# A change to a kernel

A Trainium2 kernel in raw Bass. Each change is traced through the code before it is run; then its result is given, and at the end why.

## The inputs

The reference program's inputs, by name, type and shape:

~~~text
L0_attn_x: float32 [8, 512, 256]
L0_attn_sf_w: float32 [256, 256]
L0_attn_sf_b: float32 [256]
L0_attn_mask: float32 [256, 256]
L0_attn_wq: float32 [256, 256]
L0_attn_bq: float32 [256]
L0_attn_wk: float32 [256, 256]
L0_attn_bk: float32 [256]
L0_attn_wv: float32 [256, 256]
L0_attn_bv: float32 [256]
L0_attn_wo: float32 [256, 256]
L0_attn_bo: float32 [256]
L0_attn_ff1_w: float32 [1024, 256]
L0_attn_ff1_b: float32 [1024]
L0_attn_ff2_w: float32 [256, 1024]
L0_attn_ff2_b: float32 [256]
L0_attn_g1: float32 [256]
L0_attn_b1: float32 [256]
L0_attn_g2: float32 [256]
L0_attn_b2: float32 [256]
L0_attn_g3: float32 [256]
L0_attn_b3: float32 [256]
L0_ffn_centroids: float32 [8, 256]
L0_ffn_ln_g: float32 [8, 256]
L0_ffn_ln_b: float32 [8, 256]
L0_ffn_w1: float32 [8, 1024, 256]
L0_ffn_b1: float32 [8, 1024]
L0_ffn_w2: float32 [8, 256, 1024]
L0_ffn_b2: float32 [8, 256]
~~~

## The kernel

This version passes the check below. Parts that the changes do not touch are left out, as marked.

~~~python
from contextlib import ExitStack
import concourse.bass as bass
from concourse import mybir
ALU = mybir.AluOpType
ACT = mybir.ActivationFunctionType
AX = mybir.AxisListType
F32 = mybir.dt.float32
BF16 = mybir.dt.bfloat16
I32 = mybir.dt.int32
U32 = mybir.dt.uint32
P = 128
NB, S, H = 8, 512, 256
NT = S // P
KD = H // P
NH, D = 16, 16
FF = 4 * H
FM = FF // P
NG = 4
NE = 8
N_TOK = NB * S
N_SLOT = (N_TOK + NE * (P - 1)) // P
XW = H + 4
EPS = 1e-5
UN = 3
assert N_SLOT % UN == 0
C_G1, C_B1, C_G2, C_B2, C_G3, C_B3, C_BQ, C_BK, C_F1B, C_ME, C_MO = 0, 2, 4, 6, 8, 10, 12, 14, 16, 24, 25
NCOL = 26
NCON = 2 * P + S + 2 * NT * NE + NT
NSLC = NE * 32 + NE * NE + N_SLOT * NE + N_SLOT
E_G, E_B, E_B1, E_B2 = 0, 2, 4, 12
EW = 12 + H
class Signal:
    def __init__(self, sem, per, step=1, ahead=0):
        self.sem, self.per, self.step, self.ahead = sem, per, step, ahead
    def inc(self, ins):
        return ins.then_inc(self.sem, self.step)
    def wait(self, eng, rnd, k=None):
        k = self.per if k is None else k
        value = rnd * (self.per * self.step) + (k + self.ahead) * self.step
        if isinstance(value, int) and value <= 0:
            return
        eng.wait_ge(self.sem, value)
class Chain:
    def __init__(self, eng, sem, per, ahead=0):
        self.eng, self.sem, self.per, self.k, self.ahead = eng, sem, per, 0, ahead
    def begin(self, rnd):
        self.rnd, self.k = rnd, self.ahead
    def link(self, ins):
        self.k += 1
        ins.then_inc(self.sem, 1)
        self.eng.wait_ge(self.sem, self.rnd * self.per + self.k)
    def end(self):
        assert self.k == self.per + self.ahead, (self.k, self.per)
def build(nc, x, sfw, sfm, wq, wk, wv, wo, ff1, ff2, cent, rows, cols, consts, slotc, w1, w2, epack, out):
    xs_dram = nc.dram_tensor("token_store", (N_TOK + P, XW), F32, kind="Internal").ap()
    table = nc.dram_tensor("slot_table", ((NE + 1) * N_TOK, 1), I32, kind="Internal").ap()
    ctx = ExitStack()
    with ctx:
        def sb(name, shape, dt=F32, stack=ctx):
            return stack.enter_context(nc.sbuf_tensor(name, shape, dt))
        def signal(name, per, step=1, ahead=0):
            return Signal(ctx.enter_context(nc.semaphore(name)), per, step, ahead)
        ps = ctx.enter_context(nc.psum_tensor("ps", [P, 8, 512], F32))
# ... lines 64 to 99 left out
def phase_1(nc, stack, signal, sb_, ps, g):
    def sb(name, shape, dt=F32):
        return sb_(name, shape, dt, stack)
    con, slc, nhalf, ident, tri_u, causal = g["con"], g["slc"], g["nhalf"], g["ident"], g["tri_u"], g["causal"]
    x, xs_dram, table = g["x"], g["xs_dram"], g["table"]
# ... lines 105 to 109 left out
    woT = sb("woT", [P, KD, H])
    ff1T = sb("ff1T", [P, KD, FF])
    ff2T = sb("ff2T", [P, FM, H])
    centT = sb("centT", [P, KD, NE])
    rowb = sb("rowb", [P, 4, H])
    col = sb("col", [P, NCOL])
    triu_b = sb("triu_b", [P, P], BF16)
    ones_b = sb("ones_b", [P, P], BF16)
    padid = sb("padid", [P, (NE + 1) * N_TOK // P], I32)
    zrow = sb("zrow", [P, XW])
    parts, at = {}, 0
    for name, size in (("xin", NT * H), ("xkf", NT * H), ("x1", NT * H), ("xh", NT * H), ("xT", KD * S), ("qT", KD * S),
                       ("kT", KD * 2 * S), ("vA", NT * NH * 32), ("att", 2 * 4 * S), ("num", S), ("ctxt", NT * H)):
        parts[name] = g["arena"][:, at:at + size]
        at += size
    assert at <= NE * FM * H
    def tiles(name):
        return parts[name].rearrange("p (t h) -> p t h", h=H)
    xin = tiles("xin")
    xkf = tiles("xkf")
    x1 = tiles("x1")
    xh = tiles("xh")
    ctxt = tiles("ctxt")
    xT = parts["xT"].rearrange("p (k s) -> p k s", k=KD)
    qT = parts["qT"].rearrange("p (k s) -> p k s", k=KD)
    kT = parts["kT"].rearrange("p (k g s) -> p k g s", k=KD, g=2)
    vA = parts["vA"].rearrange("p (t h c) -> p t h c", t=NT, h=NH)
    att = parts["att"].rearrange("p (b f s) -> p b f s", b=2, f=4)
    num = parts["num"]
    x2 = sb("x2", [P, NT, H])
    den = sb("den", [P, NT, 4])
    rden = sb("rden", [P, NT, 4])
    xh3 = sb("xh3", [P, NT, H])
    xT3 = sb("xT3", [P, KD, S])
    hT = sb("hT", [P, FM, S])
    ctxT = hT[:, 0:KD, :]
    sfM = hT[:, 0, :].rearrange("p (k h) -> p k h", k=KD)
    r2 = sb("r2", [P, NT, H])
    x4 = sb("x4", [P, NT, XW])
    x4T = xT3
# ... lines 150 to 160 left out
    cnt, til, end = sb("cnt", [1, NE]), sb("til", [1, NE]), sb("end", [1, NE])
    stats = {w: sb(f"st_{w}", [P, NT, 6]) for w in ("ln1", "ln2", "ln3", "ln4")}
    mv = {w: sb(f"mv_{w}", [P, NT, 2]) for w in stats}
    rstd = {w: sb(f"rs_{w}", [P, NT]) for w in stats}
    s_load, s_load_a, s_load_f = g["s_load"], g["s_load_a"], g["s_load_f"]
    spare, eps4 = g["spare"], g["eps4"]
    s_const = signal("s_const", 2)
    s_fill = signal("s_fill", 3)
    s_x = signal("s_x", 1, 16)
    s_pa = signal("s_pa", 1)
    s_pb = signal("s_pb", 1)
    s_var = {w: signal(f"s_var_{w}", 1) for w in stats}
    s_eps = {w: signal(f"s_eps_{w}", 1) for w in stats}
    s_rs = {w: signal(f"s_rs_{w}", 1) for w in stats}
    s_xh = {w: signal(f"s_xh_{w}", 1) for w in stats}
    s_T = {w: signal(f"s_T_{w}", 2) for w in stats}
    s_Te = {w: signal(f"s_Te_{w}", 1) for w in stats}
    s_Td = {w: signal(f"s_Td_{w}", 1) for w in stats}
    s_sf = signal("s_sf", 2)
    s_x1 = signal("s_x1", 2)
    s_xb2 = signal("s_xb2", 1)
    s_q = signal("s_q", 2)
    s_k = signal("s_k", 2)
    s_v = signal("s_v", 2)
    s_qe = signal("s_qe", 2)
    s_ke = signal("s_ke", 2)
    s_ve = signal("s_ve", 2)
    STEPS = NG * NT
    s_s = signal("s_s", STEPS)
    s_sa = signal("s_sa", STEPS)
    s_sm = signal("s_sm", STEPS)
    s_sd = signal("s_sd", STEPS)
    s_av = signal("s_av", STEPS)
    s_num = signal("s_num", NG)
    s_ct = signal("s_ct", NG)
    s_ctx = signal("s_ctx", NG)
    s_cT = signal("s_cT", 2)
    s_cTa = signal("s_cTa", 1)
    s_cTd = signal("s_cTd", 1)
    s_wo = signal("s_wo", 2)
    s_x2 = signal("s_x2", 2)
    s_r2 = signal("s_r2", 1)
    s_f1 = signal("s_f1", FM)
    s_f1e = signal("s_f1e", FM)
    s_f2 = signal("s_f2", 2)
    s_r3 = signal("s_r3", 2)
    s_af = signal("s_af", 1)
    s_afe = signal("s_afe", 1)
# ... lines 209 to 212 left out
    sem_cm = g["ctx"].enter_context(nc.semaphore("chain_main"))
    sem_cf = g["ctx"].enter_context(nc.semaphore("chain_ffn"))
    sem_cr = g["ctx"].enter_context(nc.semaphore("chain_route"))
    sem_ct = g["ctx"].enter_context(nc.semaphore("chain_table"))
    sem_cp = g["ctx"].enter_context(nc.semaphore("chain_pool"))
    LAST_FILL = 12
    PER_MAIN = 3 + 2 * NG
    PER_FFN = 6 + NT
    PER_RANK = 3
    def row(k):
        return rowb[:, k, :].unsqueeze(1).broadcast_to([P, NT, H])
    def statistics(who, eng, b, w, src, chain):
        if who == "dve":
            for t in range(NT):
                last = eng.bn_stats(stats[w][:, t, :], src[:, t, 0:H])
            chain.link(last)
            eng.tensor_copy(spare[:, 1:2], spare[:, 0:1])
            for t in range(NT):
                last = eng.bn_aggr(mv[w][:, t, :], stats[w][:, t, :])
            s_var[w].inc(last)
        elif who == "pool":
            s_var[w].wait(eng, b)
            s_eps[w].inc(eng.tensor_tensor(rstd[w][:, :], mv[w][:, :, 1], eps4[:, 0:NT], ALU.add))
            s_eps[w].wait(eng, b)
            s_rs[w].inc(eng.tensor_tensor(rstd[w][:, :], rstd[w][:, :], nhalf[:, 0:NT], ALU.pow))
    def normalise(who, eng, b, w, src, dst, ready):
        if who == "dve":
            ready(eng)
            s_rs[w].wait(eng, b)
            for t in range(NT):
                last = eng.tensor_scalar(dst[:, t, 0:H], src[:, t, 0:H], mv[w][:, t, 0:1], rstd[w][:, t:t + 1],
                                         ALU.subtract, ALU.mult)
            s_xh[w].inc(last)
    def transposes(who, eng, b, w, src, dst, banks, gc=None, bc=None, second="act", free=None):
        if who == "pe":
            s_xh[w].wait(eng, b)
            if free:
                free(eng)
            for kd in range(KD):
                for t in range(NT):
                    last = eng.transpose(ps[:, banks[kd], t * P:(t + 1) * P], src[:, t, kd * P:(kd + 1) * P], ident)
                s_T[w].inc(last)
            return
        for kd, owner, sig in ((0, "act", s_Te[w]), (1, second, s_Td[w])):
            if who != owner:
                continue
            s_T[w].wait(eng, b, kd + 1)
            o, i = dst[:, kd, :], ps[:, banks[kd], :]
            if owner == "act":
                if gc is None:
                    sig.inc(eng.activation(o, i, ACT.Copy))
                else:
                    sig.inc(eng.activation(o, i, ACT.Identity, bias=col[:, bc + kd:bc + kd + 1],
                                           scale=col[:, gc + kd:gc + kd + 1]))
            elif gc is None:
                sig.inc(eng.tensor_copy(o, i))
            else:
                sig.inc(eng.tensor_scalar(o, i, col[:, gc + kd:gc + kd + 1], col[:, bc + kd:bc + kd + 1],
                                          ALU.mult, ALU.add))
    def load_x(who, eng, b):
        if who == "sp":
            s_pa.wait(eng, b - 1)
            s_pb.wait(eng, b - 1)
            s_xh["ln1"].wait(eng, b - 1)
            s_x.inc(eng.dma_start(xin[:, :, :], x[bass.ds(b * S, S), :].rearrange("(t p) h -> p t h", p=P)))
    def load_w1(who, eng, b):
        if who == "sp":
            g["s_w1"].inc(eng.dma_start(g["w1_sb"][:, bass.ds(b * (KD * FF), KD * FF)],
                                        g["w1"][bass.ds(b * P, P), :]))
    def pre_a(who, eng, b):
        if who == "pool":
            s_x.wait(eng, b)
            s_xh["ln2"].wait(eng, b - 1)
            s_pa.inc(eng.tensor_tensor(x1[:, :, :], xin[:, :, :], row(0), ALU.add))
    def pre_b(who, eng, b):
        if who == "pool":
            s_r2.wait(eng, b - 1)
            s_pb.inc(eng.tensor_tensor(xkf[:, :, :], xin[:, :, :], row(2), ALU.add))
    def ln1(who, eng, b, chain):
        if who == "dve":
            s_x.wait(eng, b)
        statistics(who, eng, b, "ln1", xin, chain)
        normalise(who, eng, b, "ln1", xin, xh, lambda e: s_T["ln2"].wait(e, b - 1))
    def ln1_T(who, eng, b):
        def free(e):
            s_sa.wait(e, b - 1)
        if who == "act":
            s_v.wait(eng, b - 1)
        transposes(who, eng, b, "ln1", xh, xT, (0, 1), C_G1, C_B1, "act", free)
    def sf(who, eng, b):
        if who == "pe":
            s_Te["ln1"].wait(eng, b)
            s_Td["ln1"].wait(eng, b)
            s_sd.wait(eng, b - 1)
            for t in range(NT):
                for kd in range(KD):
                    last = eng.matmul(ps[:, 2 + t // 2, (t % 2) * H:(t % 2) * H + H], xT[:, kd, t * P:(t + 1) * P],
                                      sfT[:, kd, :], start=kd == 0, stop=kd == KD - 1)
                if t % 2:
                    s_sf.inc(last)
        elif who == "dve":
            s_pa.wait(eng, b)
            for i in range(2):
                s_sf.wait(eng, b, i + 1)
                v = x1[:, 2 * i:2 * i + 2, :]
                s_x1.inc(eng.tensor_tensor(v, ps[:, 2 + i, :].rearrange("p (t h) -> p t h", t=2), v, ALU.add))
            s_x1.wait(eng, b)
    def pre2(who, eng, b):
        if who == "pool":
            s_x1.wait(eng, b)
            s_xh["ln3"].wait(eng, b - 1)
            s_r2.wait(eng, b - 1)
            s_xb2.inc(eng.tensor_tensor(x2[:, :, :], x1[:, :, :], row(1), ALU.add))
    def ln2(who, eng, b, chain):
        statistics(who, eng, b, "ln2", x1, chain)
        normalise(who, eng, b, "ln2", x1, xh, lambda e: s_T["ln1"].wait(e, b))
    def ln2_T(who, eng, b):
        def free(e):
            s_cTa.wait(e, b - 1)
            s_cTd.wait(e, b - 1)
        if who in ("act", "dve"):
            s_sf.wait(eng, b)
        transposes(who, eng, b, "ln2", xh, xT, (0, 1), C_G2, C_B2, "dve", free)
    def queries_keys(who, eng, b):
        if who == "pe":
            if isinstance(b, int) and b == 0:
                s_load_a.wait(eng, 0)
            s_Te["ln2"].wait(eng, b)
            s_Td["ln2"].wait(eng, b)
            for w, b0, sig in ((wqT, 2, s_q), (wkT, 4, s_k)):
                if b0 == 2:
                    s_x1.wait(eng, b)
                else:
                    s_x2.wait(eng, b - 1)
                for m in range(KD):
                    for kd in range(KD):
                        last = eng.matmul(ps[:, b0 + m, :], w[:, kd, m * P:(m + 1) * P], xT[:, kd, :],
                                          start=kd == 0, stop=kd == KD - 1)
                    sig.inc(last)
        elif who == "act":
            s_s.wait(eng, b - 1)
            for m in range(KD):
                s_q.wait(eng, b, m + 1)
                s_qe.inc(eng.activation(qT[:, m, :], ps[:, 2 + m, :], ACT.Identity, bias=col[:, C_BQ + m:C_BQ + m + 1]))
        elif who == "dve":
            s_s.wait(eng, b - 1)
            for m in range(KD):
                s_k.wait(eng, b, m + 1)
                for par, mask in ((0, C_ME), (1, C_MO)):
                    last = eng.tensor_scalar(kT[:, m, par, :], ps[:, 4 + m, :], col[:, C_BK + m:C_BK + m + 1],
                                             col[:, mask:mask + 1], ALU.add, ALU.mult)
                s_ke.inc(last)
    def values(who, eng, b):
        if who == "pe":
            for t in range(NT):
                if t == 2:
                    s_pos.wait(eng, b - 2)
                for kd in range(KD):
                    last = eng.matmul(ps[:, t // 2, (t % 2) * H:(t % 2) * H + H], xT[:, kd, t * P:(t + 1) * P],
                                      wvT[:, kd, :], start=kd == 0, stop=kd == KD - 1)
                if t % 2:
                    s_v.inc(last)
        elif who == "dve":
            s_av.wait(eng, b - 1)
            for i in range(2):
                s_v.wait(eng, b, i + 1)
                for j in range(2):
                    last = eng.tensor_tensor(vA[:, 2 * i + j, :, 0:D],
                                             ps[:, i, j * H:(j + 1) * H].rearrange("p (h d) -> p h d", h=NH),
                                             rowb[:, 3, :].rearrange("p (h d) -> p h d", h=NH), ALU.add)
                s_ve.inc(last)
    def scores(who, eng, b, n):
        gt, gp, kt = n // 8, (n // 4) % 2, n % 4
        q0, w = kt * P, S - kt * P
        buf = n % 2
        if who == "pe":
            if n == 0:
                s_qe.wait(eng, b)
                s_ke.wait(eng, b)
                s_ve.wait(eng, b)
            else:
                s_sa.wait(eng, b, n)
                s_sd.wait(eng, b, n)
            for s in range(4):
                r = slice(32 * s, 32 * s + 32)
                last = eng.matmul(ps[:, s, q0:S], kT[r, gt, gp, q0:q0 + P], qT[r, gt, q0:S], start=True, stop=True)
            s_s.inc(last)
        elif who == "act":
            s_s.wait(eng, b, n + 1)
            s_av.wait(eng, b, n - 1)
            s_sa.inc(eng.activation(att[:, buf, 0:2, q0:S], ps[:, 0:2, q0:S], ACT.Relu))
        elif who == "pool":
            s_sa.wait(eng, b, n + 1)
            v = att[:, buf, 0:2, q0:q0 + P]
            s_sm.inc(eng.tensor_tensor(v, v, causal[:, 0:P].unsqueeze(1).broadcast_to([P, 2, P]), ALU.mult))
        elif who == "dve":
            s_s.wait(eng, b, n + 1)
            s_av.wait(eng, b, n - 1)
            for s in (2, 3):
                last = eng.scalar_tensor_tensor(out=att[:, buf, s, q0:S], in0=ps[:, s, q0:S], scalar=0.0,
                                                in1=causal[:, 0:w], op0=ALU.max, op1=ALU.mult)
            s_sd.inc(last)
    def weigh(who, eng, b, n):
        if who != "pe":
            return
        gt, gp, kt = n // 8, (n // 4) % 2, n % 4
        q0, buf = kt * P, n % 2
        s_sm.wait(eng, b, n + 1)
        s_sd.wait(eng, b, n + 1)
        if n == 0:
            s_ke.wait(eng, b)
        elif kt == 0:
            s_num.wait(eng, b, n // 4)
        for s in range(4):
            head = 8 * gt + 2 * s + gp
            last = eng.matmul(ps[32 * s:32 * s + 32, 4, q0:S], vA[:, kt, head, :], att[:, buf, s, q0:S],
                              start=kt == 0, stop=kt == NT - 1)
        s_av.inc(last)
    def group_out(who, eng, b, grp, chain):
        gt, gp = grp // 2, grp % 2
        if who == "act":
            s_av.wait(eng, b, 4 * grp + 4)
            if grp == 0:
                s_ct.wait(eng, b - 1)
            else:
                s_ct.wait(eng, b, grp)
            s_num.inc(eng.activation(num[:, :], ps[:, 4, :], ACT.Copy))
        elif who == "pe":
            s_num.wait(eng, b, grp + 1)
            if grp:
                s_ctx.wait(eng, b, grp)
            for t in range(NT):
                last = eng.transpose(ps[:, 5, t * P:(t + 1) * P], num[:, t * P:(t + 1) * P], ident)
            s_ct.inc(last)
        elif who == "dve":
            s_ct.wait(eng, b, grp + 1)
            v = ps[:, 5, :].rearrange("p (t s c) -> p t s c", t=NT, s=4)
            chain.link(eng.tensor_scalar(den[:, :, :], v[:, :, :, D], 1e-9, None, ALU.add))
            chain.link(eng.reciprocal(rden[:, :, :], den[:, :, :]))
            if grp == 0:
                s_cT.wait(eng, b - 1)
            o = ctxt[:, :, :].rearrange("p t (g s q d) -> p g q t s d", g=2, s=4, q=2)
            for t in range(NT):
                last = eng.tensor_tensor(o[:, gt, gp, t], v[:, t, :, 0:D],
                                         rden[:, t, :].unsqueeze(2).broadcast_to([P, 4, D]), ALU.mult)
            s_ctx.inc(last)
    def ctx_T(who, eng, b, ffn, next_x):
        if who == "pe":
            s_ctx.wait(eng, b)
            if next_x:
                s_Te["ln1"].wait(eng, b + 1)
                s_Td["ln1"].wait(eng, b + 1)
            else:
                s_sa.wait(eng, b)
            for kd in range(KD):
                for t in range(NT):
                    last = eng.transpose(ps[:, kd, t * P:(t + 1) * P], ctxt[:, t, kd * P:(kd + 1) * P], ident)
                s_cT.inc(last)
        elif who in ("act", "dve"):
            kd = 0 if who == "act" else 1
            s_cT.wait(eng, b, kd + 1)
            if ffn:
                s_f2.wait(eng, b - 1)
            else:
                s_const.wait(eng, 0)
            if who == "act":
                s_cTa.inc(eng.activation(ctxT[:, 0, :], ps[:, 0, :], ACT.Copy))
            else:
                s_cTd.inc(eng.tensor_copy(ctxT[:, 1, :], ps[:, 1, :]))
    def proj_o(who, eng, b):
        if who == "pe":
            s_cTa.wait(eng, b)
            s_cTd.wait(eng, b)
            for t in range(NT):
                for kd in range(KD):
                    last = eng.matmul(ps[:, 4 + t // 2, (t % 2) * H:(t % 2) * H + H], ctxT[:, kd, t * P:(t + 1) * P],
                                      woT[:, kd, :], start=kd == 0, stop=kd == KD - 1)
                if t % 2:
                    s_wo.inc(last)
        elif who == "dve":
            s_xb2.wait(eng, b)
            for i in range(2):
                s_wo.wait(eng, b, i + 1)
                v = x2[:, 2 * i:2 * i + 2, :]
                s_x2.inc(eng.tensor_tensor(v, ps[:, 4 + i, :].rearrange("p (t h) -> p t h", t=2), v, ALU.add))
            s_x2.wait(eng, b)
    def residual2(who, eng, b):
        if who == "pool":
            s_x2.wait(eng, b)
            s_xh["ln4"].wait(eng, b - 1)
            s_r2.inc(eng.tensor_tensor(r2[:, :, :], xkf[:, :, :], x2[:, :, :], ALU.add))
    def ln3(who, eng, b, chain, between):
        statistics(who, eng, b, "ln3", x2, chain)
        between()
        normalise(who, eng, b, "ln3", x2, xh3, lambda e: s_T["ln3"].wait(e, b - 1))
    def ln3_T(who, eng, b):
        def free(e):
            s_afe.wait(e, b - 1)
            s_Td["ln4"].wait(e, b - 1)
        if who in ("act", "dve"):
            s_af.wait(eng, b - 1)
        transposes(who, eng, b, "ln3", xh3, xT3, (6, 7), C_G3, C_B3, "act", free)
    def ffn1(who, eng, b, m):
        if who == "pe":
            if m == 0:
                s_Te["ln3"].wait(eng, b)
                s_Td["ln3"].wait(eng, b)
            if m >= 2:
                s_f1e.wait(eng, b, m - 1)
# ... lines 522 to 524 left out
            s_f1.inc(last)
        elif who == "act":
            s_f1.wait(eng, b, m + 1)
            if m == 0:
                s_f2.wait(eng, b - 1)
                s_wo.wait(eng, b)
            s_f1e.inc(eng.activation(hT[:, m, :], ps[:, 6 + m % 2, :], ACT.Relu,
                                     bias=col[:, C_F1B + m:C_F1B + m + 1]))
    def ffn2(who, eng, b, t, half):
        if who == "pe":
            if t == 0 and half == 0:
                s_f1e.wait(eng, b)
            for m in range(4 * half, 4 * half + 4):
                last = eng.matmul(ps[:, 6 + t // 2, (t % 2) * H:(t % 2) * H + H], hT[:, m, t * P:(t + 1) * P],
                                  ff2T[:, m, :], start=m == 0, stop=m == FM - 1)
            if t % 2 and half:
                s_f2.inc(last)
        elif who == "dve" and t % 2 and half:
            i = t // 2
            s_f2.wait(eng, b, i + 1)
            s_r2.wait(eng, b)
            v = r2[:, 2 * i:2 * i + 2, :]
            s_r3.inc(eng.tensor_tensor(v, ps[:, 6 + i, :].rearrange("p (t h) -> p t h", t=2), v, ALU.add))
            if i:
                s_r3.wait(eng, b)
    def ln4(who, eng, b, chain):
        statistics(who, eng, b, "ln4", r2, chain)
        normalise(who, eng, b, "ln4", r2, x4, lambda e: (s_xstore.wait(e, b - 1), s_T["ln4"].wait(e, b - 1)))
    def ln4_T(who, eng, b):
        def free(e):
            s_r3.wait(e, b)
        transposes(who, eng, b, "ln4", x4, x4T, (6, 7), None, None, "dve", free)
    def affinity(who, eng, b, chain):
        if who == "pe":
            s_Te["ln4"].wait(eng, b)
            s_Td["ln4"].wait(eng, b)
            for t in range(NT):
                for kd in range(KD):
                    last = eng.matmul(ps[:, 6, t * NE:(t + 1) * NE], x4T[:, kd, t * P:(t + 1) * P], centT[:, kd, :],
                                      start=kd == 0, stop=kd == KD - 1)
            s_af.inc(last)
        elif who == "dve":
            s_af.wait(eng, b)
            s_rk.wait(eng, b - 1)
            d8 = g["desc8"].rearrange("p (t e) -> p t e", t=NT)
            s_afe.inc(eng.tensor_copy(aff[:, :, :], ps[:, 6, 0:NT * NE].rearrange("p (t e) -> p t e", t=NT)))
            s_afe.wait(eng, b)
            chain.link(eng.tensor_reduce(x4[:, :, H], aff[:, :, :], AX.X, ALU.max))
            chain.link(eng.tensor_tensor(ohf[:, :, :], aff[:, :, :],
                                         x4[:, :, H].unsqueeze(2).broadcast_to([P, NT, NE]), ALU.is_equal))
            chain.link(eng.tensor_tensor(ohf[:, :, :], ohf[:, :, :], d8, ALU.mult))
            chain.link(eng.tensor_reduce(amax2[:, :], ohf[:, :, :], AX.X, ALU.max))
            chain.link(eng.tensor_copy(cum[:, 0, :], cum[:, NT, :]))
            s_oh.inc(eng.tensor_tensor(oh[:, :, :], ohf[:, :, :],
                                       amax2[:, :].unsqueeze(2).broadcast_to([P, NT, NE]), ALU.is_equal))
            s_oh.wait(eng, b)
            for t in range(NT):
                chain.link(eng.tensor_tensor(cum[:, t + 1, :], cum[:, t, :], oh[:, t, :], ALU.add))
        elif who == "sp":
            s_oh.wait(eng, b)
            s_xstore.inc(eng.dma_start(xs_dram[bass.ds(b * S, S), :].rearrange("(t p) c -> p t c", p=P), x4[:, :, :]))
    def rank(who, eng, b, chain):
        if who == "pe":
            eng.wait_ge(sem_cf, b * PER_FFN + PER_FFN)
# ... lines 589 to 605 left out
    def scatter_ids(who, eng, b):
        if who == "pool":
            for t in range(NT):
                s_scat[t].wait(eng, b - 1)
            s_pos.wait(eng, b)
            eng.tensor_tensor(spare[:, 3:4], spare[:, 2:3], spare[:, 2:3], ALU.add)
            for t in range(NT):
                s_scat[t].inc(eng.indirect_dma_start(
                    out=table, out_offset=bass.IndirectOffsetOnAxis(ap=posi[:, t:t + 1], axis=0),
                    in_=toki[:, t:t + 1], in_offset=None))
    def iteration(who, eng, i, main, ffn, rk, chains, next_x):
        cm, cf, cr = chains.get("m"), chains.get("f"), chains.get("r")
# ... lines 618 to 623 left out
        dve_only, not_dve = ("dve", None) if who == "dve" else (None, who)
        units = []
        if ffn:
            units = [lambda m=m: ffn1(who, eng, f, m) for m in range(FM)]
            units += [lambda t=t, h=h: ffn2(who, eng, f, t, h) for t in range(NT) for h in range(2)]
        def fill(count):
            for unit in units[:count]:
                unit()
            del units[:count]
        if main:
            if next_x:
                load_x(who, eng, i + 1)
            load_w1(who, eng, i)
            pre2(who, eng, i)
            queries_keys(who, eng, i)
        if rk:
            rank(who, eng, i - 2, cr)
            scatter_ids(who, eng, i - 2)
        if ffn:
            ln3_T(who, eng, f)
        if main:
            values(who, eng, i)
            fill(2)
            for n in range(STEPS + 1):
                if n < STEPS:
                    scores(who, eng, i, n)
                if n:
                    weigh(who, eng, i, n - 1)
                if n and n % 4 == 0:
                    group_out(act_only, eng, i, n // 4 - 1, cm)
                if n % 4 == 1 and n > 1 and n < STEPS:
                    group_out(others, eng, i, n // 4 - 1, cm)
                if n == 8 and next_x:
                    ln1(who, eng, i + 1, cm)
                    pre_a(who, eng, i + 1)
                if ffn and n == LAST_FILL + 1:
                    assert not units
                    ln4(who, eng, f, cf)
                fill(1 if n else 2)
            if ffn:
                ln4_T(who, eng, f)
            if next_x:
                ln1_T(who, eng, i + 1)
            group_out(others, eng, i, NG - 1, cm)
            if next_x:
                sf(who, eng, i + 1)
            ctx_T(who, eng, i, ffn, next_x)
            if ffn:
                affinity(not_dve, eng, f, cf)
            proj_o(not_dve, eng, i)
            if next_x:
                ln2(who, eng, i + 1, cm)
                ln2_T(who, eng, i + 1)
            proj_o(dve_only, eng, i)
            ln3(who, eng, i, cm, lambda: ffn and affinity(dve_only, eng, f, cf))
            residual2(who, eng, i)
            if next_x:
                pre_b(who, eng, i + 1)
        else:
            fill(len(units))
            ln4(who, eng, f, cf)
            ln4_T(who, eng, f)
            affinity(who, eng, f, cf)
            if who == "dve":
                cr.end()
                cr.begin(f)
            rank(who, eng, f, cr)
            scatter_ids(who, eng, f)
        if who == "dve":
            if main:
                if not next_x:
                    cm.k += 2
                cm.end()
            if ffn:
                cf.end()
            if rk:
                cr.end()
    def run(who, eng):
        chains = {}
        if who == "dve":
            chains = {"m": Chain(eng, sem_cm, PER_MAIN), "f": Chain(eng, sem_cf, PER_FFN),
                      "r": Chain(eng, sem_cr, PER_RANK)}
            chains["m"].begin(0)
        cm = chains.get("m")
        ln1(who, eng, 0, cm)
        pre_a(who, eng, 0)
        pre_b(who, eng, 0)
        ln1_T(who, eng, 0)
        sf(who, eng, 0)
        ln2(who, eng, 0, cm)
        ln2_T(who, eng, 0)
        if who == "dve":
            cm.ahead = cm.k
        iteration(who, eng, 0, True, False, False, chains, True)
        if who == "pe":
            s_load_f.wait(eng, 0)
# ... lines 720 to 726 left out
    def load_w2(eng):
        s_wo.wait(eng, NB - 1)
        s_num.wait(eng, NB - 1)
        s_x2.wait(eng, NB - 1)
        s_r2.wait(eng, NB - 1)
        for e in range(NE):
            g["s_w2"].inc(eng.dma_start(g["arena"][:, e * FM * H:(e + 1) * FM * H], g["w2"][e * P:(e + 1) * P, :]))
    with nc.Block() as block:
        @block.sync
        def _(eng):
            load_x("sp", eng, 0)
            for sig, d, src in ((s_load, con[:, :], g["consts"]), (s_load, col[:, :], g["cols"]),
                                (s_load, sfT[:, :, :], g["sfw"]), (s_load, sfM[:, :, :], g["sfm"]),
                                (s_load, rowb[:, :, :], g["rows"]),
# ... lines 741 to 772 left out
        def _(eng):
            s_load.wait(eng, 0)
            run("act", eng)
        @block.tensor
        def _(eng):
            s_load.wait(eng, 0)
            s_const.wait(eng, 0)
            s_fill.wait(eng, 0)
            run("pe", eng)
            s_cnt.inc(eng.matmul(ps[0:1, 0, 0:NE], ones_b[:, 0:1], cum[:, NT, :], start=True, stop=True))
        @block.vector
        def _(eng):
            eng.memset(spare[:, 0:2], 0.0)
            s_load.wait(eng, 0)
            s_fill.wait(eng, 0)
            eng.tensor_copy(triu_b[:, :], tri_u)
            s_pos.inc(eng.tensor_copy(tokf[:, :], g["tok0"]))
            s_const.inc(eng.tensor_tensor(sfT[:, :, :], sfT[:, :, :], sfM[:, :, :], ALU.mult))
            s_const.inc(eng.tensor_copy(ohf[:, :, :], g["desc8"].rearrange("p (t e) -> p t e", t=NT)))
            s_const.wait(eng, 0)
            run("dve", eng)
            s_load_f.wait(eng, 0)
            s_cnt.wait(eng, 0)
            ch = Chain(eng, sem_ct, 0)
# ... lines 797 to 806 left out
            t8 = tmp[:, 0:NE * 32].rearrange("p (e k) -> p e k", e=NE)
            ch.link(eng.tensor_tensor(t8, cnt[:, :].unsqueeze(2).broadcast_to([1, NE, 32]), k128, ALU.is_gt))
            ch.link(eng.tensor_reduce(til[:, :], t8, AX.X, ALU.add))
            t8 = tmp[:, 0:NE * NE].rearrange("p (e f) -> p e f", e=NE)
            ch.link(eng.tensor_tensor(t8, til[:, :].unsqueeze(1).broadcast_to([1, NE, NE]), le, ALU.mult))
            ch.link(eng.tensor_reduce(end[:, :], t8, AX.X, ALU.add))
            ind = tmp[:, 0:N_SLOT * NE].rearrange("p (j e) -> p j e", e=NE)
            eb = end[:, :].unsqueeze(1).broadcast_to([1, N_SLOT, NE])
            tabf = g["tabf"]
            ch.link(eng.tensor_tensor(ind, eb, jj, ALU.is_le))
# ... lines 817 to 828 left out
def phase_2(nc, stack, signal, sb_, ps, g):
    def sb(name, shape, dt=F32):
        return sb_(name, shape, dt, stack)
# ... lines 832 to 835 left out
    R = range(UN)
# ... lines 837 to 862 left out
    def wait(eng, n, m, u, ago=0):
        sg[n].wait(eng, m, u + 1 - ago)
    def wait_d(eng, d, m, u, ago=0):
        k = u - ago
        d[k % UN].wait(eng, m + k // UN)
    def at(m, u, ahead):
        k = u + ahead
        return m + k // UN, k % UN
    def fetch_ids(who, eng, m, u):
        if who == "sp":
            j = m * UN + u
            wait(eng, "ids2", m, u, UN)
            wait_d(eng, d_xg, m, u, UN)
            row = eng.value_load(tab[0:1, bass.ds(j + N_SLOT, 1)], min_val=0, max_val=NE * N_TOK)
            d_ids[u].inc(eng.dma_start(ids[u][:, :], table[bass.ds(row, P), :]))
    def fetch_ep(who, eng, m, u):
        if who == "sp":
            j = m * UN + u
            wait(eng, "y", m, u, UN)
            wait(eng, "hTa", m, u, UN)
            row = eng.value_load(tab[0:1, bass.ds(j + 2 * N_SLOT, 1)], min_val=0, max_val=(NE - 1) * P)
            d_ep[u].inc(eng.dma_start(ep[u][:, :], epack[bass.ds(row, P), :]))
    def gather(who, eng, m, u):
        if who == "pool":
            wait_d(eng, d_ids, m, u)
            wait(eng, "xh", m, u, UN)
            wait(eng, "xx", m, u, UN)
            eng.tensor_tensor(carry[:, u:u + 1], spare[:, 2:3], spare[:, 2:3], ALU.add)
            d_xg[u].inc(eng.indirect_dma_start(out=xg[u][:, :], out_offset=None, in_=xs_dram,
                                               in_offset=bass.IndirectOffsetOnAxis(ap=ids[u][:, :], axis=0)))
    def stats(who, eng, m, u, k, src, dst, done, ready):
        if who == "dve":
            sg[f"st{k}"].inc(eng.bn_stats(st[k][u][:, :], src))
# ... lines 896 to 906 left out
    def norm(who, eng, m, u):
        if who in ("dve", "act"):
            wait_d(eng, d_xg, m, u)
        stats(who, eng, m, u, 0, xg[u][:, 0:H], xh[u][:, :], "xh", lambda e: wait(e, "xT", m, u, UN))
        if who == "act":
            wait(eng, "al", m, u, UN)
# ... lines 913 to 920 left out
    def keep_ids(who, eng, m, u):
        if who == "pool":
            wait_d(eng, d_out, m, u, UN)
            sg["ids2"].inc(eng.tensor_tensor(ids2[u][:, :], ids[u][:, :], zero[:, :], ALU.add))
# ... lines 925 to 968 left out
        elif who in ("act", "dve"):
# ... lines 970 to 993 left out
    def finish(who, eng, m, u):
        if who == "dve":
            wait(eng, "xx", m, u)
            wait(eng, "al", m, u)
            wait(eng, "y", m, u)
            sg["r"].inc(eng.scalar_tensor_tensor(out=rr[u][:, :], in0=rr[u][:, :], scalar=al[u][:, :], in1=xx[u][:, :],
                                                 op0=ALU.mult, op1=ALU.add))
            wait(eng, "r", m, u)
        stats(who, eng, m, u, 1, rr[u][:, :], oo[u][:, :], "o", lambda e: wait_d(e, d_out, m, u, UN))
    def scatter(who, eng, m, u):
        if who == "pool":
            wait(eng, "o", m, u)
            eng.tensor_tensor(spare[:, 3:4], spare[:, 2:3], spare[:, 2:3], ALU.add)
            d_out[u].inc(eng.indirect_dma_start(out=out, out_offset=bass.IndirectOffsetOnAxis(ap=ids2[u][:, :], axis=0),
                                                in_=oo[u][:, :], in_offset=None, bounds_check=N_TOK - 1,
                                                oob_is_err=False))
    def slot(who, eng, m, u, first=False, last=False):
# ... lines 1011 to 1033 left out
    def run(who, eng):
        M = N_SLOT // UN
# ... lines 1036 to 1060 left out
        def _(eng):
            run("sp", eng)
        @block.gpsimd
        def _(eng):
            s_zero.inc(eng.memset(zero[:, :], 0))
            s_zero.wait(eng, 0)
            run("pool", eng)
        @block.scalar
        def _(eng):
            run("act", eng)
        @block.tensor
        def _(eng):
            g["s_w1"].wait(eng, 0)
            g["s_w2"].wait(eng, 0)
            run("pe", eng)
        @block.vector
        def _(eng):
            run("dve", eng)
def kernel(**inputs):
# ... lines 1080 to 1083 left out
    def by_rows(w):
        return np.ascontiguousarray(w.T.reshape(-1, P, w.shape[0]).transpose(1, 0, 2))
    def column(v):
        return v.reshape(-1, P).T
    f32 = np.float32
    c = "L0_attn_"
    half = (np.arange(P) // D % 2)[:, None]
    scale = f32(D ** -0.5)
# ... lines 1092 to 1096 left out
    consts = np.concatenate([
        np.eye(P), i[:, None] < i[None, :], i[:, None] <= np.arange(S)[None, :],
        np.broadcast_to(np.tile(NE - e, NT), (P, NT * NE)), np.broadcast_to(np.tile(e * N_TOK, NT), (P, NT * NE)),
        i[:, None] + P * np.arange(NT)[None, :]], axis=1).astype(f32)
    slotc = np.concatenate([np.tile(P * np.arange(32), NE), np.tril(np.ones((NE, NE))).ravel(),
# ... lines 1102 to 1114 left out
    for name, v in arrays.items():
        v = np.ascontiguousarray(v)
        feed[f"in_{name}"] = v
        args.append(nc.dram_tensor(f"in_{name}", v.shape, mybir.dt.from_np(v.dtype), kind="ExternalInput").ap())
    out = nc.dram_tensor("out_y", (N_TOK, H), F32, kind="ExternalOutput").ap()
# ... lines 1120 to 1123 left out
~~~

## The check

Each version is built for the chip and then run in the instruction-level simulator with its race detector on. The run must end, and the outputs must be finite and agree with the reference within bounds. A version can fail by a data race, a semaphore race, a deadlock, NaN or inf, wrong values, a read of memory that it has not written, or a refusal by the build. The simulator fills memory that was never written with NaN and refuses most reads of bytes that still belong to an earlier tile.

## Change 1, to the kernel above

~~~diff
--- before.py
+++ after.py
@@ -113,6 +113,7 @@
     centT = sb("centT", [P, KD, NE])
     rowb = sb("rowb", [P, 4, H])
     col = sb("col", [P, NCOL])
+    bkm = sb("bkm", [P, KD])
     triu_b = sb("triu_b", [P, P], BF16)
     ones_b = sb("ones_b", [P, P], BF16)
     padid = sb("padid", [P, (NE + 1) * N_TOK // P], I32)
@@ -164,7 +165,7 @@
     rstd = {w: sb(f"rs_{w}", [P, NT]) for w in stats}
     s_load, s_load_a, s_load_f = g["s_load"], g["s_load_a"], g["s_load_f"]
     spare, eps4 = g["spare"], g["eps4"]
-    s_const = signal("s_const", 2)
+    s_const = signal("s_const", 3)
     s_fill = signal("s_fill", 3)
     s_x = signal("s_x", 1, 16)
     s_pa = signal("s_pa", 1)
@@ -184,9 +185,10 @@
     s_v = signal("s_v", 2)
     s_qe = signal("s_qe", 2)
     s_ke = signal("s_ke", 2)
+    s_ka = signal("s_ka", 2)
     s_ve = signal("s_ve", 2)
     STEPS = NG * NT
-    s_s = signal("s_s", STEPS)
+    s_s = signal("s_s", 2 * STEPS)
     s_sa = signal("s_sa", STEPS)
     s_sm = signal("s_sm", STEPS)
     s_sd = signal("s_sd", STEPS)
@@ -195,8 +197,7 @@
     s_ct = signal("s_ct", NG)
     s_ctx = signal("s_ctx", NG)
     s_cT = signal("s_cT", 2)
-    s_cTa = signal("s_cTa", 1)
-    s_cTd = signal("s_cTd", 1)
+    s_cTa = signal("s_cTa", 2)
     s_wo = signal("s_wo", 2)
     s_x2 = signal("s_x2", 2)
     s_r2 = signal("s_r2", 1)
@@ -219,12 +220,23 @@
     PER_MAIN = 3 + 2 * NG
     PER_FFN = 6 + NT
     PER_RANK = 3
+    last_stats = {}
     def row(k):
         return rowb[:, k, :].unsqueeze(1).broadcast_to([P, NT, H])
-    def statistics(who, eng, b, w, src, chain):
+    def row_stats(eng, w, src, half):
+        for t in (2 * half, 2 * half + 1):
+            last = eng.bn_stats(stats[w][:, t, :], src[:, t, 0:H])
+        return last
+    def add_product(who, eng, b, w, ready, bank, dst, done, chain):
+        for i in range(2):
+            ready.wait(eng, b, i + 1)
+            v = dst[:, 2 * i:2 * i + 2, :]
+            done.inc(eng.tensor_tensor(v, ps[:, bank + i, :].rearrange("p (t h) -> p t h", t=2), v, ALU.add))
+            done.wait(eng, b, i + 1)
+            last = row_stats(eng, w, dst, i)
+        return last
+    def statistics(who, eng, b, w, last, chain):
         if who == "dve":
-            for t in range(NT):
-                last = eng.bn_stats(stats[w][:, t, :], src[:, t, 0:H])
             chain.link(last)
             eng.tensor_copy(spare[:, 1:2], spare[:, 0:1])
             for t in range(NT):
@@ -289,9 +301,12 @@
             s_r2.wait(eng, b - 1)
             s_pb.inc(eng.tensor_tensor(xkf[:, :, :], xin[:, :, :], row(2), ALU.add))
     def ln1(who, eng, b, chain):
+        last = None
         if who == "dve":
             s_x.wait(eng, b)
-        statistics(who, eng, b, "ln1", xin, chain)
+            row_stats(eng, "ln1", xin, 0)
+            last = row_stats(eng, "ln1", xin, 1)
+        statistics(who, eng, b, "ln1", last, chain)
         normalise(who, eng, b, "ln1", xin, xh, lambda e: s_T["ln2"].wait(e, b - 1))
     def ln1_T(who, eng, b):
         def free(e):
@@ -299,7 +314,7 @@
         if who == "act":
             s_v.wait(eng, b - 1)
         transposes(who, eng, b, "ln1", xh, xT, (0, 1), C_G1, C_B1, "act", free)
-    def sf(who, eng, b):
+    def sf(who, eng, b, chain):
         if who == "pe":
             s_Te["ln1"].wait(eng, b)
             s_Td["ln1"].wait(eng, b)
@@ -312,24 +327,19 @@
                     s_sf.inc(last)
         elif who == "dve":
             s_pa.wait(eng, b)
-            for i in range(2):
-                s_sf.wait(eng, b, i + 1)
-                v = x1[:, 2 * i:2 * i + 2, :]
-                s_x1.inc(eng.tensor_tensor(v, ps[:, 2 + i, :].rearrange("p (t h) -> p t h", t=2), v, ALU.add))
-            s_x1.wait(eng, b)
+            return add_product(who, eng, b, "ln2", s_sf, 2, x1, s_x1, chain)
     def pre2(who, eng, b):
         if who == "pool":
             s_x1.wait(eng, b)
             s_xh["ln3"].wait(eng, b - 1)
             s_r2.wait(eng, b - 1)
             s_xb2.inc(eng.tensor_tensor(x2[:, :, :], x1[:, :, :], row(1), ALU.add))
-    def ln2(who, eng, b, chain):
-        statistics(who, eng, b, "ln2", x1, chain)
+    def ln2(who, eng, b, last, chain):
+        statistics(who, eng, b, "ln2", last, chain)
         normalise(who, eng, b, "ln2", x1, xh, lambda e: s_T["ln1"].wait(e, b))
     def ln2_T(who, eng, b):
         def free(e):
             s_cTa.wait(e, b - 1)
-            s_cTd.wait(e, b - 1)
         if who in ("act", "dve"):
             s_sf.wait(eng, b)
         transposes(who, eng, b, "ln2", xh, xT, (0, 1), C_G2, C_B2, "dve", free)
@@ -354,14 +364,16 @@
             for m in range(KD):
                 s_q.wait(eng, b, m + 1)
                 s_qe.inc(eng.activation(qT[:, m, :], ps[:, 2 + m, :], ACT.Identity, bias=col[:, C_BQ + m:C_BQ + m + 1]))
+            for m in range(KD):
+                s_k.wait(eng, b, m + 1)
+                s_ka.inc(eng.activation(kT[:, m, 0, :], ps[:, 4 + m, :], ACT.Identity, bias=bkm[:, m:m + 1],
+                                        scale=col[:, C_ME:C_ME + 1]))
         elif who == "dve":
             s_s.wait(eng, b - 1)
             for m in range(KD):
                 s_k.wait(eng, b, m + 1)
-                for par, mask in ((0, C_ME), (1, C_MO)):
-                    last = eng.tensor_scalar(kT[:, m, par, :], ps[:, 4 + m, :], col[:, C_BK + m:C_BK + m + 1],
-                                             col[:, mask:mask + 1], ALU.add, ALU.mult)
-                s_ke.inc(last)
+                s_ke.inc(eng.tensor_scalar(kT[:, m, 1, :], ps[:, 4 + m, :], col[:, C_BK + m:C_BK + m + 1],
+                                           col[:, C_MO:C_MO + 1], ALU.add, ALU.mult))
     def values(who, eng, b):
         if who == "pe":
             for t in range(NT):
@@ -388,17 +400,20 @@
         if who == "pe":
             if n == 0:
                 s_qe.wait(eng, b)
+                s_ka.wait(eng, b)
                 s_ke.wait(eng, b)
                 s_ve.wait(eng, b)
-            else:
-                s_sa.wait(eng, b, n)
-                s_sd.wait(eng, b, n)
             for s in range(4):
+                if n and s == 0:
+                    s_sa.wait(eng, b, n)
+                elif n and s == 2:
+                    s_sd.wait(eng, b, n)
                 r = slice(32 * s, 32 * s + 32)
                 last = eng.matmul(ps[:, s, q0:S], kT[r, gt, gp, q0:q0 + P], qT[r, gt, q0:S], start=True, stop=True)
-            s_s.inc(last)
+                if s % 2:
+                    s_s.inc(last)
         elif who == "act":
-            s_s.wait(eng, b, n + 1)
+            s_s.wait(eng, b, 2 * n + 1)
             s_av.wait(eng, b, n - 1)
             s_sa.inc(eng.activation(att[:, buf, 0:2, q0:S], ps[:, 0:2, q0:S], ACT.Relu))
         elif who == "pool":
@@ -406,7 +421,7 @@
             v = att[:, buf, 0:2, q0:q0 + P]
             s_sm.inc(eng.tensor_tensor(v, v, causal[:, 0:P].unsqueeze(1).broadcast_to([P, 2, P]), ALU.mult))
         elif who == "dve":
-            s_s.wait(eng, b, n + 1)
+            s_s.wait(eng, b, 2 * n + 2)
             s_av.wait(eng, b, n - 1)
             for s in (2, 3):
                 last = eng.scalar_tensor_tensor(out=att[:, buf, s, q0:S], in0=ps[:, s, q0:S], scalar=0.0,
@@ -417,13 +432,16 @@
             return
         gt, gp, kt = n // 8, (n // 4) % 2, n % 4
         q0, buf = kt * P, n % 2
-        s_sm.wait(eng, b, n + 1)
-        s_sd.wait(eng, b, n + 1)
         if n == 0:
+            s_ka.wait(eng, b)
             s_ke.wait(eng, b)
         elif kt == 0:
             s_num.wait(eng, b, n // 4)
         for s in range(4):
+            if s == 0:
+                s_sm.wait(eng, b, n + 1)
+            elif s == 2:
+                s_sd.wait(eng, b, n + 1)
             head = 8 * gt + 2 * s + gp
             last = eng.matmul(ps[32 * s:32 * s + 32, 4, q0:S], vA[:, kt, head, :], att[:, buf, s, q0:S],
                               start=kt == 0, stop=kt == NT - 1)
@@ -468,41 +486,35 @@
                 for t in range(NT):
                     last = eng.transpose(ps[:, kd, t * P:(t + 1) * P], ctxt[:, t, kd * P:(kd + 1) * P], ident)
                 s_cT.inc(last)
-        elif who in ("act", "dve"):
-            kd = 0 if who == "act" else 1
-            s_cT.wait(eng, b, kd + 1)
+        elif who == "act":
             if ffn:
                 s_f2.wait(eng, b - 1)
             else:
                 s_const.wait(eng, 0)
-            if who == "act":
-                s_cTa.inc(eng.activation(ctxT[:, 0, :], ps[:, 0, :], ACT.Copy))
-            else:
-                s_cTd.inc(eng.tensor_copy(ctxT[:, 1, :], ps[:, 1, :]))
-    def proj_o(who, eng, b):
-        if who == "pe":
-            s_cTa.wait(eng, b)
-            s_cTd.wait(eng, b)
-            for t in range(NT):
+            for kd in range(KD):
+                s_cT.wait(eng, b, kd + 1)
+                s_cTa.inc(eng.activation(ctxT[:, kd, :], ps[:, kd, :], ACT.Copy))
+    def proj_o(who, eng, b, tiles):
+        if who == "pe":
+            if tiles[0] == 0:
+                s_cTa.wait(eng, b)
+            for t in tiles:
                 for kd in range(KD):
                     last = eng.matmul(ps[:, 4 + t // 2, (t % 2) * H:(t % 2) * H + H], ctxT[:, kd, t * P:(t + 1) * P],
                                       woT[:, kd, :], start=kd == 0, stop=kd == KD - 1)
                 if t % 2:
                     s_wo.inc(last)
-        elif who == "dve":
+    def add_o(who, eng, b, chain):
+        if who == "dve":
             s_xb2.wait(eng, b)
-            for i in range(2):
-                s_wo.wait(eng, b, i + 1)
-                v = x2[:, 2 * i:2 * i + 2, :]
-                s_x2.inc(eng.tensor_tensor(v, ps[:, 4 + i, :].rearrange("p (t h) -> p t h", t=2), v, ALU.add))
-            s_x2.wait(eng, b)
+            return add_product(who, eng, b, "ln3", s_wo, 4, x2, s_x2, chain)
     def residual2(who, eng, b):
         if who == "pool":
             s_x2.wait(eng, b)
             s_xh["ln4"].wait(eng, b - 1)
             s_r2.inc(eng.tensor_tensor(r2[:, :, :], xkf[:, :, :], x2[:, :, :], ALU.add))
-    def ln3(who, eng, b, chain, between):
-        statistics(who, eng, b, "ln3", x2, chain)
+    def ln3(who, eng, b, last, chain, between):
+        statistics(who, eng, b, "ln3", last, chain)
         between()
         normalise(who, eng, b, "ln3", x2, xh3, lambda e: s_T["ln3"].wait(e, b - 1))
     def ln3_T(who, eng, b):
@@ -545,10 +557,9 @@
             s_r2.wait(eng, b)
             v = r2[:, 2 * i:2 * i + 2, :]
             s_r3.inc(eng.tensor_tensor(v, ps[:, 6 + i, :].rearrange("p (t h) -> p t h", t=2), v, ALU.add))
-            if i:
-                s_r3.wait(eng, b)
-    def ln4(who, eng, b, chain):
-        statistics(who, eng, b, "ln4", r2, chain)
+            s_r3.wait(eng, b, i + 1)
+            last_stats["ln4"] = row_stats(eng, "ln4", r2, i)
+    def ln4(who, eng, b):
         normalise(who, eng, b, "ln4", r2, x4, lambda e: (s_xstore.wait(e, b - 1), s_T["ln4"].wait(e, b - 1)))
     def ln4_T(who, eng, b):
         def free(e):
@@ -656,32 +667,36 @@
                 if n == 8 and next_x:
                     ln1(who, eng, i + 1, cm)
                     pre_a(who, eng, i + 1)
-                if ffn and n == LAST_FILL + 1:
+                fill(1 if n else 2)
+                if ffn and n == LAST_FILL:
                     assert not units
-                    ln4(who, eng, f, cf)
-                fill(1 if n else 2)
+                    statistics(who, eng, f, "ln4", last_stats.get("ln4"), cf)
+            if ffn:
+                ln4(who, eng, f)
+            if next_x:
+                ln1_T(who, eng, i + 1)
             if ffn:
                 ln4_T(who, eng, f)
-            if next_x:
-                ln1_T(who, eng, i + 1)
             group_out(others, eng, i, NG - 1, cm)
             if next_x:
-                sf(who, eng, i + 1)
+                last = sf(who, eng, i + 1, cm)
             ctx_T(who, eng, i, ffn, next_x)
             if ffn:
                 affinity(not_dve, eng, f, cf)
-            proj_o(not_dve, eng, i)
+            proj_o(who, eng, i, (0, 1, 2))
             if next_x:
-                ln2(who, eng, i + 1, cm)
+                ln2(who, eng, i + 1, last, cm)
                 ln2_T(who, eng, i + 1)
-            proj_o(dve_only, eng, i)
-            ln3(who, eng, i, cm, lambda: ffn and affinity(dve_only, eng, f, cf))
+            proj_o(who, eng, i, (3,))
+            last = add_o(who, eng, i, cm)
+            ln3(who, eng, i, last, cm, lambda: ffn and affinity(dve_only, eng, f, cf))
             residual2(who, eng, i)
             if next_x:
                 pre_b(who, eng, i + 1)
         else:
             fill(len(units))
-            ln4(who, eng, f, cf)
+            statistics(who, eng, f, "ln4", last_stats.get("ln4"), cf)
+            ln4(who, eng, f)
             ln4_T(who, eng, f)
             affinity(who, eng, f, cf)
             if who == "dve":
@@ -709,8 +724,8 @@
         pre_a(who, eng, 0)
         pre_b(who, eng, 0)
         ln1_T(who, eng, 0)
-        sf(who, eng, 0)
-        ln2(who, eng, 0, cm)
+        last = sf(who, eng, 0, cm)
+        ln2(who, eng, 0, last, cm)
         ln2_T(who, eng, 0)
         if who == "dve":
             cm.ahead = cm.k
@@ -787,6 +802,8 @@
             s_fill.wait(eng, 0)
             eng.tensor_copy(triu_b[:, :], tri_u)
             s_pos.inc(eng.tensor_copy(tokf[:, :], g["tok0"]))
+            s_const.inc(eng.tensor_tensor(bkm[:, :], col[:, C_BK:C_BK + KD], col[:, C_ME:C_ME + 1].broadcast_to([P, KD]),
+                                          ALU.mult))
             s_const.inc(eng.tensor_tensor(sfT[:, :, :], sfT[:, :, :], sfM[:, :, :], ALU.mult))
             s_const.inc(eng.tensor_copy(ohf[:, :, :], g["desc8"].rearrange("p (t e) -> p t e", t=NT)))
             s_const.wait(eng, 0)
~~~

### Trace

1. The hunks in order.
- New SBUF tile `bkm` [128, 2] fp32; `s_const` per 2 to 3.
- New `s_ka` (per 2); `s_s` per 16 to 32; `s_cTd` removed; `s_cTa` per 1 to 2.
- `bn_stats` moves into `row_stats`; `add_product` does add, self-wait and stats per half; `ln1`, `sf`, `ln2` use them.
- `ln2_T` loses the `s_cTd` wait.
- `queries_keys`: ScalarE now reads banks 4, 5 and writes `kT[:, m, 0, :]`; VectorE writes only `kT[:, m, 1, :]`.
- `scores`: waits on `s_sa`, `s_sd` split per bank pair; two `s_s` increments per step.
- `weigh`: adds `s_ka`; `s_sm` and `s_sd` move into the loop.
- `ctx_T`: ScalarE copies both banks 0, 1; `proj_o` takes `tiles`; new `add_o`.
- `ffn2`: stats per half; `ln4` only normalises.
- `iteration`: ln4 statistics at n == 12, `ln4` after the loop, `ln1_T` before `ln4_T`, `proj_o` split around `ln2_T`.
- Prologue: VectorE writes `bkm` and increments `s_const`.

2. Key evacuation, banks 4 and 5. TensorE writes `ps[:, 4 + m, :]` and increments `s_k` after each m, so `s_k` is 1 then 2 in batch 0.
ScalarE: `s_k.wait(eng, b, m + 1)`, then reads `ps[:, 4 + m, :]`, all 128 partitions and 512 columns.
VectorE: the same `s_k.wait(eng, b, m + 1)`, then `tensor_scalar` from the same `ps[:, 4 + m, :]`.
Does anything order the two readers? ScalarE's earlier waits are `s_s` (value 0 at b = 0, skipped) and `s_q`. It never waits on `s_ke` in `queries_keys`. VectorE waits on `s_s` and `s_k` only, never on `s_ka`. The waits on `s_ka` and `s_ke` stand only on TensorE, in `scores` and `weigh`, after both reads.
Before the change VectorE alone read banks 4 and 5 here, while ScalarE read banks 2 and 3.
The Trainium skill, page PSUM — Partial Sum Buffer, states that two engines on one bank and quadrant at once raise a collision error. It includes a ScalarE read against a VectorE read, and says colliding readers get wrong data. Both readers are released by the same increment, so the pair is unordered in batch 0, m = 0, on every schedule. This is a PSUM bank conflict on bank 4, and again on bank 5.

3. `bkm`: who writes it before the first read? VectorE writes it in the prologue with an `s_const` increment. ScalarE reads it as `bias=bkm[:, m:m + 1]` in batch 0. The ScalarE block waits only on `s_load`. However, the read follows `s_k`, which TensorE increments after `s_const.wait(eng, 0)`, now value 3. All three increments are required, so the write has completed. The value matches too: scale·x + bk·mask equals (x + bk)·mask. Operands are [P, 1] fp32 SBUF pointers, of a form the activation takes. Count: three `s_const.inc` are printed against per 3; any increment in the omitted lines is not visible.

4. `s_s` arithmetic. Per is 32, with increments at s = 1 and s = 3.
- n = 0: ScalarE waits for 1 (banks 0, 1), VectorE for 2 (banks 2, 3).
- n = 7: 15 and 16.
- n = 15: 31 and 32.
`s_s.wait(eng, b - 1)` is 32·b, which covers every read of `qT` and `kT` in the previous batch. The Trainium skill, page TensorE: Matmul & The Clock Gate, states that matmuls start and end in program order, so the increment at s = 1 also covers s = 0.
ScalarE reads banks 0, 1 while TensorE writes 2, 3: different banks. TensorE rewrites banks 0, 1 after `s_sa.wait(eng, b, n)` and banks 2, 3 after `s_sd.wait(eng, b, n)`, which match their readers. At n = 0, banks 2, 3 are released by `s_qe` and banks 0, 1 by `s_ve`.

5. `weigh`. s = 0, 1 read `att[:, buf, 0:2]` after `s_sm` reaches n + 1; s = 2, 3 read after `s_sd` reaches n + 1. Bank 4 at n = 0 waits for both `s_ka` and `s_ke`. Bank 5 is next written by the `group_out` transposes, later on TensorE than `scores` n = 0 with its waits on both signals. Writes into `att` still follow `s_av.wait(eng, b, n - 1)`.

6. `ctx_T` and `proj_o`. The removed VectorE block took with it the waits `s_cT`, `s_f2` or `s_const`, and the `s_cTd` increment.
ScalarE now increments `s_cTa` twice per batch, matching per 2. `proj_o` waits for 2·b + 2 at `tiles[0] == 0`; the call with `(3,)` follows on the same queue. `ln2_T` waits on `s_cTa` for batch i before overwriting banks 0, 1.
`s_wo` increments at t = 1 and t = 3, two per batch. Tiles 2 and 3 share bank 5 but are separate groups in disjoint columns, each finished before the next `start`. VectorE reads bank 5 only after `s_wo` reaches 2.
Deadlock? TensorE in `ln2_T` waits on `s_xh["ln2"]`, which VectorE produces in `ln2` before `add_o` waits on `s_wo`. No cycle forms.
Does VectorE still need `s_cT`? `group_out` has its own `s_cT.wait(eng, b - 1)` before writing `ctxt`.

7. `add_product`. Each half adds, waits `done.wait(eng, b, i + 1)`, then runs `bn_stats` on the rows just written, so the same-engine read is guarded. `statistics` links on the last `bn_stats` once, as before, so `PER_MAIN` = 11 and `PER_FFN` = 10 are unchanged. The link instruction carries no second increment. `stats[w]` is rewritten a batch later, after VectorE's own `s_rs` wait in `normalise`, which follows `s_var`.

8. ln4. There are 16 units. `fill(2)` before the loop, 2 at n = 0 and one each for n = 1 to 12 make 16, so `assert not units` holds at n = 12. `last_stats["ln4"]` is set by the last unit (t = 3, half 1) in the VectorE trace. The other engines receive a value they ignore. `r2` is rewritten by GpSimd after `s_xh["ln4"]`.

9. Reorder of `ln1_T` and `ln4_T`. TensorE: `ln1_T` waits on `s_xh["ln1"]` (from n = 8) and on `s_sa` for batch i, the full 16. `ln4_T` waits on `s_xh["ln4"]`, which VectorE issues after the loop; its waits are on the previous `s_xstore` and `s_T["ln4"]`. ScalarE copies banks 0, 1 and then bank 6; VectorE copies bank 7. All producers come earlier in their queues.

10. Lines of `ffn1`, `rank`, `iteration` and `run` are left out; nothing above rests on them. `bkm` itself holds 8 bytes per partition.

11. Weighing. Counts, chains and the reordering close. One fault stands: the unordered ScalarE and VectorE reads of banks 4 and 5 in `queries_keys`, reached in the first iteration. The forecast is a reported data race as a PSUM bank conflict. The remaining doubt is whether the detector flags a read against a read, which the Trainium skill does not say for the simulator.

Verdict before the run: it fails with a data race (chance of passing: 22 in 100).

### Result

The version failed with a data race.

~~~text
PsumBankConflict: PSUM bank conflict (core 0): Activation READ(ps) and the earlier DVE READ(ps) both use PSUM bank 4, partitions 0-31, and nothing orders them: the earlier instruction is DVE instruction #36 and engine Activation is only synchronized with DVE instructions through #35.
Prior Instruction I-2771 : DVE TensorScalarPtr wait:S[s_k]>=1 out=[dt.float32@arena_set+6656:[[16384, 128], [1, 512]]] in=[dt.float32@ps_set+2048:[[4096, 128], [1, 512]], dt.float32@col_set+14:[[26, 128], [1, 1]], dt.float32@col_set+25:[[26, 128], [1, 1]]] op0=AluOpType.add reverse0=False op1=AluOpType.mult reverse1=False apply_transpose=False is_tensor_scalar_addr=False is_scalar_tensor_tensor=False is_tensor_tensor_scan=False negate_second_output=False  update:S[s_ke]++1
Current Instruction I-544 : ACT Activation wait:S[s_k]>=1 out=[dt.float32@arena_set+6144:[[16384, 128], [1, 512]]] in=[dt.float32@ps_set+2048:[[4096, 128], [1, 512]], dt.float32@bkm_set:[[2, 128], [1, 1]], dt.float32@col_set+24:[[26, 128], [1, 1]], 0] func=ActivationFunctionType.Identity  update:S[s_ka]++1
~~~

## Trying a fix

Step 2 found this fault: I-2771, the DVE read of bank 4, and I-544, the Activation read, both wait only for `s_k` >= 1. A repair can order the two readers per bank. `s_ke` already counts VectorE's reads, and ScalarE evacuates the queries first, so ScalarE should wait.

~~~diff
--- before.py
+++ after.py
@@ -367,4 +367,5 @@
             for m in range(KD):
                 s_k.wait(eng, b, m + 1)
+                s_ke.wait(eng, b, m + 1)
                 s_ka.inc(eng.activation(kT[:, m, 0, :], ps[:, 4 + m, :], ACT.Identity, bias=bkm[:, m:m + 1],
                                         scale=col[:, C_ME:C_ME + 1]))
~~~

ScalarE reads bank 4 + m only after `s_ke` reaches 2·b + m + 1, which VectorE's read of that bank raises; bank 5 is covered by the same line. VectorE's evacuation waits on `s_s` and `s_k`, neither of which needs `s_ka` of this batch, so no cycle forms. No count or space changes. The main risk is a second fault hidden in the reordered ln4 or `proj_o` parts, whose neighbours are left out. Chance of passing: 85 in 100.

The patched version passed the check.

The run confirms that the added `s_ke.wait(eng, b, m + 1)` removes the reported conflict, and the check found no deadlock or other fault behind it; the patched version was not run on a chip. This cures the fault and keeps both engines on the key evacuation. It gives up overlap on one bank: ScalarE may read bank 4 while VectorE reads bank 5. A VectorE wait on `s_ka` would be another place to mend.

## Why change 1 failed

The rule comes from the Trainium skill, page PSUM — Partial Sum Buffer: two engines on one bank and quadrant at once collide, read against read included. In the kernel before the change, VectorE was the only reader of banks 4 and 5 in `queries_keys`, so the two evacuating engines never shared a bank there. A chip would be harmed whenever the two reads overlap in time: that page reports status 1004 and wrong data for colliding readers.

The trace in hindsight. Step 2 decided it. Two listings were loose, without effect on the verdict: step 1 counts `ln2` among the users of the new helpers, though it only takes `last`, and step 9 omits the `s_rs["ln4"]` wait that `normalise` also makes. The result settles the doubt in step 11: the detector does flag a read against a read. The same conflict on bank 5 follows from the code, but no run showed it by itself; the patched version orders the readers of both banks with one line. The count of three `s_const` increments in step 3 rested partly on left-out prologue lines, as that step said.

To carry over. When a change shares a PSUM evacuation between ScalarE and VectorE, list the bank and partitions each one reads. Two accesses to one bank and quadrant by different engines, with nothing that orders one after the other, conflict even if both only read.
